# A change to a kernel

A Trainium2 kernel in Tile for eight cores. Each change is traced through the code before it is run; then its result is given, and at the end why.

## The inputs

From the reference program:

~~~python
kernel_name = 'mk_adaln_d1_jaxref_r8_0be8da'
~~~

The reference program's inputs, by name, type and shape, before any split over the cores:

~~~text
L0_attn_x: bfloat16 [8, 512, 128]
L0_attn_pre_norm_w: bfloat16 [128]
L0_attn_conv_w: bfloat16 [128, 1, 4]
L0_attn_conv_b: bfloat16 [128]
L0_attn_w_a: bfloat16 [128, 128]
L0_attn_w_i: bfloat16 [128, 128]
L0_attn_w_v: bfloat16 [128, 128]
L0_attn_out_proj_w: bfloat16 [128, 128]
L0_attn_decay_bias: bfloat16 [128]
L0_attn_ffn_norm_w: bfloat16 [128]
L0_attn_w_gate_up: bfloat16 [1024, 128]
L0_attn_w_down: bfloat16 [128, 512]
L0_ffn_gamma: bfloat16 [128]
L0_ffn_beta: bfloat16 [128]
L0_ffn_Wr: bfloat16 [128, 8]
L0_ffn_br: bfloat16 [8]
L0_ffn_W1: bfloat16 [8, 128, 512]
L0_ffn_b1: bfloat16 [8, 512]
L0_ffn_W2: bfloat16 [8, 512, 128]
L0_ffn_b2: bfloat16 [8, 128]
L0_c: bfloat16 [8, 128]
L0_wmod: bfloat16 [128, 768]
~~~

## The kernel

This version passes the check below.

~~~python
from contextlib import ExitStack
from concourse import mybir
from concourse.masks import make_identity
from concourse.replica_groups import PhysicalAddress, get_dma_mask_from_physical, logical_to_physical_core_id
F32 = mybir.dt.float32
BF = mybir.dt.bfloat16
ALU = mybir.AluOpType
ACT = mybir.ActivationFunctionType
AX = mybir.AxisListType
ET = mybir.EngineType
ALL = ("core_a", "core_b", "hbm")
LNEXP = "natural_log_exp_and_others"
def input_shard_spec():
    return {"L0_attn_x": (ALL, None, None), "L0_c": (ALL, None)}
def kernel(tc, ins, outs):
    nc = tc.nc
    pe, act, dve, pool, sp = nc.tensor, nc.scalar, nc.vector, nc.gpsimd, nc.sync
    out = outs[0]
    g = lambda k: ins[k][(slice(None),) * len(ins[k].shape)]
    with ExitStack() as es:
        sb = es.enter_context(tc.sbuf_pool(name="sb", bufs=1))
        ps = es.enter_context(tc.psum_pool(name="ps", bufs=1))
        def S(shape, dt, name):
            return sb.tile(shape, dt, name=name)
        def bank(tag, bufs, shape=(128, 512), dt=F32):
            return ps.tile(list(shape), dt, name=tag, tag=tag, bufs=bufs)
        W = lambda: bank("w", 4)
        TR = lambda: bank("tr", 1, (128, 512), BF)
        HV = lambda t_, h: t_[:, 256 * h:256 * h + 256]
        es.enter_context(tc.manual_schedule(engines={ET.PE, ET.Activation, ET.DVE, ET.Pool, ET.SP}))
        def load(t_, src):
            sp.dma_start(out=t_, in_=src)
        def col(k):
            t_ = S([128, 1], BF, "c_" + k)
            src = g(k)
            load(t_[:], src.rearrange("a d -> d a") if len(src.shape) == 2 else src.rearrange("(d a) -> d a", a=1))
            return t_
        x_sb = S([128, 2, 2, 128], BF, "x_sb")
        xv = g("L0_attn_x")[0].rearrange("(h p j) d -> p h j d", p=128, j=2)
        load(x_sb[:, 0], xv[:, 0])
        load(x_sb[:, 1], xv[:, 1])
        cT = col("L0_c")
        wmod = S([128, 768], BF, "wmod")
        load(wmod[:, 0:256], g("L0_wmod")[:, 0:256])
        wq = S([128, 3, 128], BF, "wq")
        for i, k in enumerate(["L0_attn_w_v", "L0_attn_w_a", "L0_attn_w_i"]):
            load(wq[:, i, :], g(k))
        load(wmod[:, 256:768], g("L0_wmod")[:, 256:768])
        cw = S([128, 4], BF, "cw")
        load(cw[:], g("L0_attn_conv_w").rearrange("d a k -> d (a k)"))
        pnw = col("L0_attn_pre_norm_w")
        cvb = col("L0_attn_conv_b")
        dcb = col("L0_attn_decay_bias")
        wo = S([128, 128], BF, "wo")
        load(wo[:], g("L0_attn_out_proj_w"))
        wgu = S([128, 2, 4, 128], BF, "wgu")
        load(wgu[:], g("L0_attn_w_gate_up").rearrange("(h p c) d -> p h c d", h=2, c=4))
        fnw = col("L0_attn_ffn_norm_w")
        wd = S([128, 128, 4], BF, "wd")
        load(wd[:], g("L0_attn_w_down").rearrange("d (p c) -> d p c", c=4))
        w1 = S([128, 8, 128, 4], BF, "w1")
        w2 = S([128, 8, 4, 128], BF, "w2")
        b1 = S([128, 8, 4], BF, "b1")
        def load_w2(lo, hi):
            load(w2[:, lo:hi], g("L0_ffn_W2")[lo:hi].rearrange("e (p c) h -> p e c h", c=4))
        def load_w1(lo, hi):
            load(w1[:, lo:hi], g("L0_ffn_W1")[lo:hi].rearrange("e d (p c) -> d e p c", c=4))
        load_w2(0, 2)
        load(b1[:], g("L0_ffn_b1").rearrange("e (p c) -> p e c", c=4))
        bet = col("L0_ffn_beta")
        load_w1(0, 4)
        load_w1(4, 8)
        load_w2(2, 4)
        load_w2(4, 8)
        gam = col("L0_ffn_gamma")
        wr = S([128, 8], BF, "wr")
        load(wr[:], g("L0_ffn_Wr"))
        b2 = S([8, 128], BF, "b2")
        load(b2[:], g("L0_ffn_b2"))
        br = S([128, 8], BF, "br")
        load(br[:], g("L0_ffn_br").rearrange("(a e) -> a e", a=1).to_broadcast([128, 8]))
        act.preload_act_table_set(LNEXP)
        om = S([128, 128], BF, "om")
        dve.memset(om[:], 1.0 / 128)
        junk = S([128, 512], BF, "junk")
        dve.memset(junk[:], 0.0)
        ident = S([128, 128], BF, "ident")
        make_identity(nc, ident[:])
        identf = S([128, 128], F32, "identf")
        pool.tensor_copy(identf[:], ident[:])
        eln = S([128, 1], F32, "eln")
        dve.memset(eln[:], 1e-5)
        erm = S([128, 1], F32, "erm")
        dve.memset(erm[:], 1e-6)
        hnT = S([128, 515], BF, "hnT")
        dve.memset(hnT[:, 0:3], 0.0)
        tmask = S([32, 4], F32, "tmask")
        ones1 = S([1, 128], BF, "ones1")
        dve.memset(ones1[:], 1.0)
        onesc = S([128, 256], F32, "onesc")
        pool.memset(onesc[:], 1.0)
        dve.reduce_sum(tmask[:], identf[0:32, 0:32].rearrange("p (t e) -> p t e", t=4), axis=AX.X)
        rb1 = S([128, 8, 4], BF, "rb1")
        pieces = [(0, 2), (2, 4)]
        every = [S([128, 8, 128 * (b - a)], BF, f"every{a}") for a, b in pieces]
        osb = lambda t: next(ev[:, 0, 128 * (t - a):128 * (t - a) + 128] for ev, (a, b) in zip(every, pieces) if a <= t < b)
        for ev in every:
            pool.memset(ev[:, 1:8], 0.0)
        def warm(n, cols=256):
            t_ = bank("jk", 1)
            for _ in range(n):
                pe.matmul(t_[:, 0:cols], om[:], junk[:, 0:cols], start=True, stop=True)
        warm(12)
        xs = lambda h, j: x_sb[:, h, j, :]
        mv = S([128, 2, 2, 2], F32, "mv")
        st = S([128, 2, 2, 6], F32, "st")
        lnv = S([128, 2, 2], F32, "lnv")
        rs = S([128, 2, 2], F32, "rs")
        z = S([128, 2, 2, 128], F32, "z")
        ce_ = S([128, 1], F32, "ce_")
        sc_ = S([128, 1], BF, "sc_")
        mod = S([128, 6], F32, "mod")
        sa, ca, ga, sb_, cb, gb = [mod[:, i:i + 1] for i in range(6)]
        def stats(h):
            for j in range(2):
                dve.bn_stats(st[:, h, j, :], xs(h, j))
            for j in range(2):
                dve.bn_aggr(mv[:, h, j, :], st[:, h, j, :])
        def rstd(h):
            act.activation(lnv[:, h], mv[:, h, :, 1], ACT.Ln, bias=eln[:])
            act.activation(rs[:, h], lnv[:, h], ACT.Exp, scale=-0.5)
        hT = S([128, 512], F32, "hT")
        hb = S([128, 512], BF, "hb")
        sq = S([128, 512], BF, "sq")
        lnr = S([128, 512], F32, "lnr")
        R = S([128, 512], F32, "R")
        tj = lambda ap: ap.rearrange("d (p j) -> d j p", j=2)
        zps = [None, None]
        def znorm(h, j):
            dve.tensor_scalar(z[:, h, j], xs(h, j), mv[:, h, j, 0:1], rs[:, h, j:j + 1], op0=ALU.subtract, op1=ALU.mult)
        def ztr(h):
            zps[h] = W()
            for j in range(2):
                pe.transpose(zps[h][:, j * 128:(j + 1) * 128], z[:, h, j], identf[:])
        def hmod(h):
            dve.tensor_scalar(tj(HV(hT, h)), zps[h][:, 0:256].rearrange("d (j p) -> d j p", j=2), ca, sa, op0=ALU.mult, op1=ALU.add)
        def rms(h, src, dst, eps, lnt, Rt):
            mp_ = W()
            pe.matmul(mp_[:, 0:256], om[:], HV(dst, h), start=True, stop=True)
            act.activation(HV(lnt, h), mp_[:, 0:256], ACT.Ln, bias=eps[:])
            act.activation(HV(Rt, h), HV(lnt, h), ACT.Exp, scale=-0.5)
        stats(0)
        stats(1)
        act.activation(lnv[:, 0], mv[:, 0, :, 1], ACT.Ln, bias=eln[:])
        act.activation(ce_[:], cT[:], ACT.Exp, scale=-1.0)
        act.activation(rs[:, 0], lnv[:, 0], ACT.Exp, scale=-0.5)
        rstd(1)
        dve.tensor_scalar(ce_[:], ce_[:], 1.0, None, op0=ALU.add)
        znorm(0, 0)
        dve.reciprocal(ce_[:], ce_[:])
        znorm(0, 1)
        dve.tensor_tensor(sc_[:], ce_[:], cT[:], op=ALU.mult)
        znorm(1, 0)
        znorm(1, 1)
        xT = S([128, 512], BF, "xT")
        xtp = ps.tile([128, 512], BF, name="xo", tag="xo", bufs=2)
        for h in range(2):
            for j in range(2):
                pe.transpose(xtp[:, 256 * h + 128 * j:256 * h + 128 * j + 128], xs(h, j), ident[:])
        mp = W()
        mpb = bank("xo", 2)
        def modcol(i, o):
            one = i in (1, 4)
            pe.matmul(o, wmod[:, 128 * i:128 * i + 128], sc_[:], start=True, stop=not one)
            if one:
                pe.matmul(o, ones1[:], ones1[:, 0:1], start=False, stop=True)
        ztr(0)
        for i in range(2):
            modcol(i, mp[:, i:i + 1])
        dve.tensor_copy(mod[:, 0:2], mp[:, 0:2])
        wqp = TR()
        for j in range(3):
            pe.transpose(wqp[:, j * 128:(j + 1) * 128], wq[:, j, :], ident[:])
        ztr(1)
        hmod(0)
        hmod(1)
        for i in range(2, 6):
            modcol(i, mpb[:, i:i + 1])
        warm(5)
        wqT = S([128, 3, 128], BF, "wqT")
        act.copy(xT[:].rearrange("d (h p j) -> d h j p", h=2, j=2), xtp[:].rearrange("d (h j p) -> d h j p", h=2, j=2))
        act.copy(wqT[:].rearrange("p a b -> p (a b)"), wqp[:, 0:384])
        act.activation(HV(sq, 0), HV(hT, 0), ACT.Square)
        act.activation(HV(sq, 1), HV(hT, 1), ACT.Square)
        mp_ = [W(), W()]
        for h in range(2):
            pe.matmul(mp_[h][:, 0:256], om[:], HV(sq, h), start=True, stop=True)
            warm(2)
        act.activation(HV(lnr, 0), mp_[0][:, 0:256], ACT.Ln, bias=erm[:])
        act.activation(HV(lnr, 1), mp_[1][:, 0:256], ACT.Ln, bias=erm[:])
        act.activation(HV(R, 0), HV(lnr, 0), ACT.Exp, scale=-0.5)
        act.activation(HV(R, 1), HV(lnr, 1), ACT.Exp, scale=-0.5)
        act.preload_act_table_set("sigmoid_and_others")
        scw = S([128, 4], F32, "scw")
        dve.tensor_tensor(scw[:], cw[:], pnw[:].to_broadcast([128, 4]), op=ALU.mult)
        wk = S([128, 4, 3, 128], BF, "wk")
        def taps(k):
            dve.tensor_scalar(wk[:, k].rearrange("p a b -> p (a b)"), wqT[:].rearrange("p a b -> p (a b)"), scw[:, k:k + 1], None, op0=ALU.mult)
        dve.tensor_copy(mod[:, 2:6], mpb[:, 2:6])
        for k in range(4):
            taps(k)
        woT = S([128, 3, 128], BF, "woT")
        wot0 = bank("tr", 1)
        pe.matmul(wot0[:, 0:128], wo[:], ident[:], start=True, stop=True)
        dve.tensor_copy(woT[:, 0], wot0[:, 0:128])
        bias = S([128, 3], F32, "bias")
        bp = W()
        for j in range(3):
            pe.matmul(bp[:, j:j + 1], wqT[:, j, :], cvb[:], start=True, stop=True)
        warm(3)
        for h in range(2):
            dve.tensor_tensor(hnT[:, 3 + 256 * h:259 + 256 * h], HV(hT, h), HV(R, h), op=ALU.mult)
        Cm = S([128, 128], BF, "Cm")
        pool.tensor_tensor(Cm[:], ident[:], om[:], op=ALU.subtract)
        for h in range(2):
            pool.tensor_copy(HV(hb, h), HV(hT, h))
        sgn = S([128, 2], F32, "sgn")
        m2 = mod[:, 2:6:3]
        pool.tensor_scalar(sgn[:], m2, 0.0, 2.0, op0=ALU.is_ge, op1=ALU.mult)
        pool.tensor_scalar(sgn[:], sgn[:], -1.0, None, op0=ALU.add)
        pool.tensor_tensor(m2, m2, sgn[:], op=ALU.mult)
        pool.tensor_scalar(m2, m2, 0.25, None, op0=ALU.max)
        pool.tensor_tensor(m2, m2, sgn[:], op=ALU.mult)
        gbc = S([128, 2, 128], BF, "gbc")
        gs = S([128, 2], F32, "gs")
        pool.tensor_copy(gs[:, 0:1], gb)
        pool.tensor_tensor(gs[:, 1:2], gb, sb_, op=ALU.mult)
        gc = S([128, 1], F32, "gc")
        pool.tensor_tensor(gc[:], gb, cb, op=ALU.mult)
        sbc = S([128, 1], BF, "sbc")
        pool.tensor_copy(sbc[:], sb_)
        fnwf = S([128, 1], F32, "fnwf")
        pool.tensor_copy(fnwf[:], fnw[:])
        gamf = S([128, 1], F32, "gamf")
        betB = S([128, 128], BF, "betB")
        b1f = S([128, 8, 4], F32, "b1f")
        dga = S([128, 128], BF, "dga")
        dgaC = S([128, 128], BF, "dgaC")
        dve.tensor_copy(bias[:], bp[:, 0:3])
        dve.tensor_tensor(bias[:, 1:2], bias[:, 1:2], dcb[:], op=ALU.add)
        dve.tensor_scalar(dga[:], ident[:], ga, None, op0=ALU.mult)
        dve.tensor_scalar(dgaC[:], Cm[:], ga, None, op0=ALU.mult)
        dve.tensor_copy(gbc[:], gs[:].unsqueeze(2).to_broadcast([128, 2, 128]))
        a = S([128, 512], F32, "a")
        ig = S([128, 512], F32, "ig")
        iv = S([128, 512], F32, "iv")
        a2 = S([128, 512], F32, "a2")
        def gate(h, j, q, c0=0):
            for k in range(4):
                pe.matmul(q[:, c0:c0 + 256], wk[:, k, j, :], hnT[:, k + 256 * h:k + 256 * h + 256], start=(k == 0), stop=(k == 3))
            return q
        qa0 = gate(0, 1, W())
        qa1 = gate(1, 1, W())
        qi0 = gate(0, 2, W())
        qi1 = gate(1, 2, W())
        gp = bank("xo", 2)
        pe.matmul(gp[:, 0:128], gbc[:, 0], ident[:], start=True, stop=True)
        pe.matmul(gp[:, 128:256], gbc[:, 1], ident[:], start=True, stop=True)
        pe.matmul(gp[:, 256:257], Cm[:], sbc[:], start=True, stop=True)
        wop = bank("xo", 2)
        qv = bank("tr", 1)
        for h in range(2):
            gate(h, 0, qv, 256 * h)
        pe.matmul(wop[:, 0:128], wo[:], dgaC[:], start=True, stop=True)
        pe.matmul(wop[:, 128:256], wo[:], dga[:], start=True, stop=True)
        gpa = S([128, 257], BF, "gpa")
        gbb, sgb = gpa[:, 0:128], gpa[:, 128:256]
        csb = S([128, 1], F32, "csb")
        act.activation(HV(a, 0), qa0[:, 0:256], ACT.Sigmoid, bias=bias[:, 1:2])
        act.activation(HV(a, 1), qa1[:, 0:256], ACT.Sigmoid, bias=bias[:, 1:2])
        act.activation(HV(ig, 0), qi0[:, 0:256], ACT.Sigmoid, bias=bias[:, 2:3])
        act.activation(HV(ig, 1), qi1[:, 0:256], ACT.Sigmoid, bias=bias[:, 2:3])
        act.copy(gpa[:], gp[:, 0:257])
        act.copy(csb[:], gp[:, 256:257])
        act.preload_act_table_set("sqrt_and_others")
        ac = S([128, 512], F32, "ac")
        cd = S([128, 512], F32, "cd")
        w = S([128, 512], F32, "w_")
        s_ = S([128, 512], F32, "s_")
        rec = S([128, 512], BF, "rec")
        def decay(h):
            for n in range(4):
                if h == 0 and n % 2 == 0:
                    dve.tensor_scalar(HV(ac, n // 2), HV(a, n // 2), 1e-10, None, op0=ALU.max)
                c0 = 256 * h + 64 * n
                dve.tensor_tensor_scan(cd[:, c0:c0 + 64], ac[:, c0:c0 + 64], onesc[:, 0:64], 1e10, op0=ALU.mult, op1=ALU.mult)
        decay(0)
        decay(1)
        for h in range(2):
            pool.tensor_tensor(HV(a2, h), HV(a, h), HV(a, h), op=ALU.mult)
        for h in range(2):
            dve.scalar_tensor_tensor(HV(iv, h), HV(qv, h), bias[:, 0:1], HV(ig, h), op0=ALU.add, op1=ALU.mult)
        wguT = S([128, 2, 4, 128], BF, "wguT")
        wdT = S([128, 4, 128], BF, "wdT")
        wdTc = S([128, 4, 128], BF, "wdTc")
        wgp = [ps.tile([128, 512], BF, name="w", tag="w", bufs=4), ps.tile([128, 512], BF, name="xo", tag="xo", bufs=2)]
        wdp = bank("tr", 1)
        for hf in range(2):
            for c in range(4):
                pe.transpose(wgp[hf][:, c * 128:(c + 1) * 128], wgu[:, hf, c, :], ident[:])
        warm(4)
        for c in range(4):
            pe.matmul(wdp[:, c * 128:(c + 1) * 128], wd[:, :, c], dgaC[:], start=True, stop=True)
        for h in range(2):
            act.activation(HV(w, h), HV(a2, h), ACT.Sqrt, scale=-1.0, bias=1.0)
        act.copy(woT[:, 1:3].rearrange("p a b -> p (a b)"), wop[:, 0:256])
        act.copy(wdTc[:].rearrange("p a b -> p (a b)"), wdp[:])
        for h in range(2):
            dve.scalar_tensor_tensor(HV(cd, h), HV(cd, h), 1.0, HV(iv, h), op0=ALU.min, op1=ALU.mult)
        for h in range(2):
            dve.scalar_tensor_tensor(HV(s_, h), HV(w, h), 1e-4, HV(cd, h), op0=ALU.max, op1=ALU.mult)
        dve.tensor_tensor_scan(HV(rec, 0), HV(ac, 0), HV(s_, 0), 0.0, op0=ALU.mult, op1=ALU.add)
        dve.tensor_tensor_scan(HV(rec, 1), HV(ac, 1), HV(s_, 1), rec[:, 255:256], op0=ALU.mult, op1=ALU.add)
        Mcb = S([128, 128], BF, "Mcb")
        w2g = S([128, 8, 4, 128], BF, "w2g")
        def scale_w2(es):
            for e in es:
                pool.tensor_tensor(w2g[:, e], w2[:, e], gbb.unsqueeze(1).to_broadcast([128, 4, 128]), op=ALU.mult)
        scale_w2(range(1))
        pool.tensor_copy(betB[:], bet[:].to_broadcast([128, 128]))
        pool.tensor_scalar(rb1[:], b1[:], 0.0, None, op0=ALU.max)
        scale_w2(range(1, 6))
        pool.tensor_copy(gamf[:], gam[:])
        sq2 = S([128, 512], BF, "sq2")
        hn2T = S([128, 512], BF, "hn2T")
        x1s, m2, xos = [], [], []
        def xo_pre(h):
            xo = bank("xo", 2)
            xos.append(xo)
            pe.matmul(xo[:, 0:256], dgaC[:], HV(hb, h), start=True, stop=False)
            pe.matmul(xo[:, 0:256], Cm[:], HV(xT, h), start=False, stop=False)
            pe.matmul(xo[:, 0:256], woT[:, 1], HV(rec, h), start=False, stop=False)
        tk = lambda ap, h, j: tj(HV(ap, h))[:, j, :]
        bs = [None]
        def bs_mm(h, lhs, rhs, stop=False):
            for j in range(2):
                t = 2 * h + j
                pe.matmul(bs[0][:, t * 128:(t + 1) * 128], lhs(j), rhs(j), start=False, stop=stop)
        for h in range(2):
            x1s.append(W())
            m2.append(W())
            pe.matmul(x1s[h][:, 0:256], ident[:], HV(hb, h), start=True, stop=False)
        b1ps = bank("jk", 1)
        b1v = b1ps[:, 0:32].rearrange("p (a b) -> p a b", a=8)
        pe.matmul(b1v, ident[:], b1[:], start=True, stop=False)
        def b1mm(es):
            for e in es:
                for c in range(4):
                    pe.matmul(b1v[:, e, c:c + 1], w1[:, e, :, c], bet[:], start=False, stop=False)
        b1mm(range(5))
        wdp2 = bank("tr", 1)
        for c in range(4):
            pe.matmul(wdp2[:, c * 128:(c + 1) * 128], wd[:, :, c], dga[:], start=True, stop=True)
        b1mm(range(5, 6))
        act.copy(wdT[:].rearrange("p a b -> p (a b)"), wdp2[:])
        pe.matmul(x1s[0][:, 0:256], woT[:, 0], HV(rec, 0), start=False, stop=True)
        ces = [(e, c) for e in range(8) for c in range(4)]
        cp = bank("tr", 1)
        def cemm(n):
            for _ in range(n):
                e, c = ces.pop(0)
                pe.matmul(cp[:, e:e + 1], w2g[:, e, c, :], rb1[:, e, c:c + 1], start=(c == 0), stop=(c == 3))
        rt = S([128, 4], F32, "rt")
        x1c = S([128, 512], F32, "x1c")
        def rms2_stats(h):
            for c in range(2):
                k = 256 * h + 128 * c
                pe.matmul(m2[h][:, c:c + 1], sq2[:, k:k + 128], om[:, 0:1], start=True, stop=True)
            act.copy(HV(x1c, h), x1s[h][:, 0:256])
            act.activation(rt[:, 2 * h:2 * h + 2], m2[h][:, 0:2], ACT.Sqrt, bias=erm[:])
        def rms2_rows(h):
            dve.reciprocal(rt[:, 2 * h:2 * h + 2], rt[:, 2 * h:2 * h + 2])
            for c in range(2):
                pe.matmul(m2[h][:, 256 + 128 * c:384 + 128 * c], rt[:, 2 * h + c:2 * h + c + 1].to_broadcast([128, 128]), identf[:], start=True, stop=True)
        def rms2_apply(h):
            dve.tensor_tensor(HV(hn2T, h), HV(x1c, h), m2[h][:, 256:512], op=ALU.mult)
        act.activation(HV(sq2, 0), x1s[0][:, 0:256], ACT.Square)
        b1mm(range(6, 8))
        pe.matmul(b1ps[:, 0:32], ones1[:], junk[0:1, 0:32], start=False, stop=True)
        rms2_stats(0)
        act.copy(b1f[:], b1v)
        pe.matmul(x1s[1][:, 0:256], woT[:, 0], HV(rec, 1), start=False, stop=True)
        act.activation(HV(sq2, 1), x1s[1][:, 0:256], ACT.Square)
        xo_pre(0)
        rms2_stats(1)
        act.preload_act_table_set("silu_and_others")
        def wgu_ev(h):
            dve.tensor_scalar(wguT[:, h].rearrange("p a b -> p (a b)"), wgp[h][:], fnwf[:], None, op0=ALU.mult)
        wgu_ev(0)
        rms2_rows(0)
        wgu_ev(1)
        rms2_rows(1)
        rms2_apply(0)
        rms2_apply(1)
        dgc = S([128, 128], BF, "dgc")
        dve.tensor_scalar(dgc[:], ident[:], gc[:], None, op0=ALU.mult)
        dve.tensor_scalar(Mcb[:], Cm[:], cb, None, op0=ALU.mult)
        av = S([128, 4, 512], BF, "av")
        xcb = S([128, 512], BF, "xcb")
        sq3 = S([128, 512], BF, "sq3")
        lnr3 = S([128, 512], F32, "lnr3")
        R3 = S([128, 512], F32, "R3")
        zb = S([128, 512], BF, "zb")
        sq4 = S([128, 512], BF, "sq4")
        lnr4 = S([128, 512], F32, "lnr4")
        R4 = S([128, 512], F32, "R4")
        xnT = S([128, 512], BF, "xnT")
        hc, hd, m3, m4 = xos, [None, None], [None, None], [None, None]
        def b2_m3(h):
            m3[h] = W()
            pe.matmul(m3[h][:, 0:256], om[:], HV(sq3, h), start=True, stop=True)
        def b2_exp3(h):
            act.activation(HV(lnr3, h), m3[h][:, 0:256], ACT.Ln, bias=eln[:])
            act.activation(HV(R3, h), HV(lnr3, h), ACT.Exp, scale=-0.5)
        def b2_z(h):
            dve.tensor_tensor(HV(zb, h), hc[h][:, 0:256], HV(R3, h), op=ALU.mult)
            hd[h] = W()
            pe.matmul(hd[h][:, 0:256], Mcb[:], HV(zb, h), start=True, stop=True)
        def b2_m4(h):
            m4[h] = W()
            pe.matmul(m4[h][:, 0:256], om[:], HV(sq4, h), start=True, stop=True)
        def b2_exp4(h):
            act.activation(HV(lnr4, h), m4[h][:, 0:256], ACT.Ln, bias=eln[:])
            act.activation(HV(R4, h), HV(lnr4, h), ACT.Exp, scale=-0.5)
        slp = S([128, 2, 256], F32, "slp")
        def glu(h, c):
            gp = W()
            pe.matmul(gp[:, 0:256], wguT[:, 0, c, :], HV(hn2T, h), start=True, stop=True)
            pe.matmul(gp[:, 256:512], wguT[:, 1, c, :], HV(hn2T, h), start=True, stop=True)
            if (h, c) == (0, 0):
                act.activation(slp[:, 0], gp[:, 0:256], ACT.Silu)
                return gp
            sl = sb.tile([128, 256], F32, name="sl", tag="sl", bufs=4)
            act.activation(sl[:], gp[:, 0:256], ACT.Silu)
            if (h, c) == (1, 3):
                for k in range(4):
                    pe.matmul(xos[0][:, 0:256], wdTc[:, k, :], HV(av[:, k], 0), start=False, stop=(k == 3))
                dve.tensor_copy(HV(xcb, 0), xos[0][:, 0:256])
                dve.tensor_tensor(HV(sq3, 0), HV(xcb, 0), HV(xcb, 0), op=ALU.mult)
                b2_m3(0)
            dve.tensor_tensor(HV(av[:, c], h), sl[:], gp[:, 256:512], op=ALU.mult)
        gp0 = glu(0, 0)
        glu(0, 1)
        act.copy(slp[:, 1], gp0[:, 256:512])
        pool.tensor_tensor(HV(av[:, 0], 0), slp[:, 0], slp[:, 1], op=ALU.mult)
        glu(0, 2)
        glu(0, 3)
        glu(1, 0)
        xo_pre(1)
        glu(1, 1)
        cemm(4)
        glu(1, 2)
        cemm(4)
        glu(1, 3)
        bs[0] = bank("jk", 1)
        pe.matmul(bs[0][:].rearrange("p (a b) -> p a b", a=4), om[:], sgb.unsqueeze(1).to_broadcast([128, 4, 128]), start=True, stop=False)
        for h in range(2):
            bs_mm(h, lambda j: ident[:], lambda j: xs(h, j))
        scale_w2(range(6, 8))
        act.preload_act_table_set(LNEXP)
        def bs_av(h, c0, c1):
            for c in range(c0, c1):
                bs_mm(h, lambda j: tk(av[:, c], h, j), lambda j: wdT[:, c, :])
        for c in range(4):
            pe.matmul(xos[1][:, 0:256], wdTc[:, c, :], HV(av[:, c], 1), start=False, stop=(c == 3))
        bs_av(0, 0, 4)
        dve.tensor_copy(HV(xcb, 1), hc[1][:, 0:256])
        dve.tensor_tensor(HV(sq3, 1), HV(xcb, 1), HV(xcb, 1), op=ALU.mult)
        b2_m3(1)
        pe.matmul(cp[:, 48:56], betB[:], wr[:], start=True, stop=True)
        for h in range(2):
            bs_mm(h, lambda j: tk(hb, h, j), lambda j: dga[:])
            bs_mm(h, lambda j: tk(rec, h, j), lambda j: woT[:, 2])
        brb = S([128, 8], F32, "brb")
        b2_exp3(0)
        b2_exp3(1)
        ce = S([128, 8], F32, "ce")
        cb2 = S([128, 8], F32, "cb2")
        tot = S([128, 1], F32, "tot")
        ddT = S([128, 4, 8], F32, "ddT")
        xcg = S([128, 256], F32, "xcg")
        xc1 = S([128, 256], BF, "xc1")
        b2_z(0)
        act.activation(HV(sq4, 0), hd[0][:, 0:256], ACT.Square, bias=csb[:])
        dve.tensor_tensor(brb[:], cp[:, 48:56], br[:], op=ALU.add)
        bs_av(1, 0, 4)
        b2_m4(0)
        b2_z(1)
        pe.matmul(cp[:, 8:16], b2[:], ident[0:8, 0:8], start=True, stop=True)
        cemm(16)
        dve.tensor_scalar(xcg[:], hd[0][:, 0:256], csb[:], gamf[:], op0=ALU.add, op1=ALU.mult)
        b2_exp4(0)
        dve.tensor_scalar(xc1[:], hd[1][:, 0:256], csb[:], None, op0=ALU.add)
        dve.tensor_tensor(HV(sq4, 1), xc1[:], xc1[:], op=ALU.mult)
        for h in range(2):
            bs_mm(h, lambda j: tk(zb, h, j), lambda j: dgc[:])
        cemm(8)
        b2_m4(1)
        dve.tensor_tensor(HV(xnT, 0), xcg[:], HV(R4, 0), op=ALU.mult)
        b2_exp4(1)
        acc = S([128, 4, 128], F32, "acc")
        dd = S([32, 128], BF, "dd")
        ddd = S([32, 4, 128], BF, "ddd")
        lg = S([128, 4, 8], F32, "lg")
        t8 = S([128, 4, 8], F32, "t8")
        G = S([128, 4, 8], F32, "G")
        mk = S([128, 4, 8], F32, "mk")
        sm = S([128, 4], F32, "sm")
        GT = S([32, 128], BF, "GT")
        bc = lambda ap: ap.to_broadcast([128, 4, 8])
        lp = cp[:, 64:96]
        def logits(h):
            for j in range(2):
                t = 2 * h + j
                pe.matmul(lp[:, t * 8:t * 8 + 8], tk(xnT, h, j), wr[:], start=True, stop=True)
        def router(k):
            if k == 0:
                dve.tensor_tensor(lg[:], lp.rearrange("p (a b) -> p a b", a=4), brb[:].unsqueeze(1).to_broadcast([128, 4, 8]), op=ALU.add)
                for t in range(4):
                    dve.max(t8[:, t], lg[:, t])
            elif k == 1:
                dve.tensor_tensor(mk[:], lg[:], bc(t8[:, :, 1:2]), op=ALU.is_ge)
                dve.tensor_tensor(lg[:], lg[:], bc(t8[:, :, 0:1]), op=ALU.subtract)
            elif k == 2:
                act.activation(G[:], lg[:], ACT.Exp)
            elif k == 3:
                dve.reduce_sum(sm[:], G[:], axis=AX.X)
                dve.reciprocal(sm[:], sm[:])
                dve.tensor_tensor(G[:], G[:], mk[:], op=ALU.mult)
                dve.tensor_tensor(G[:], G[:], bc(sm[:].unsqueeze(2)), op=ALU.mult)
        h1s = {}
        def cols(hs):
            return (0, 512) if len(hs) == 2 else (256 * hs[0], 256 * hs[0] + 256)
        def up_(e, hs, on_dve=(2,), cs=range(4)):
            lo, hi = cols(hs)
            h1 = h1s[e] if e in h1s else sb.tile([128, 4, 512], BF, name="h1", tag="h1", bufs=4)
            for c in cs:
                q = W()
                pe.matmul(q[:, 0:hi - lo], w1[:, e, :, c], xnT[:, lo:hi], start=True, stop=True)
                if c in on_dve:
                    dve.tensor_scalar(h1[:, c, lo:hi], q[:, 0:hi - lo], b1f[:, e, c:c + 1], 0.0, op0=ALU.add, op1=ALU.max)
                else:
                    act.activation(h1[:, c, lo:hi], q[:, 0:hi - lo], ACT.Relu, bias=b1f[:, e, c:c + 1])
            h1s[e] = h1
        ys = {}
        def dn(e, ts, tag=None):
            h1 = h1s[e]
            if tag:
                ys[e] = bank(tag, 2 if tag == "xo" else 1)
            y = ys[e]
            for t in ts:
                for c in range(4):
                    pe.matmul(y[:, t * 128:(t + 1) * 128], tk(h1[:, c], t // 2, t % 2), w2g[:, e, c, :],
                              start=(c == 0), stop=(c == 3))
        def gating(e, hs):
            y = ys[e]
            for h in hs:
                for j in range(2):
                    t = 2 * h + j
                    dve.scalar_tensor_tensor(osb(t) if e == 7 else acc[:, t], y[:, t * 128:(t + 1) * 128], G[:, t, e:e + 1],
                                             acc[:, t], op0=ALU.mult, op1=ALU.add)
        H0, H1, HB = (0,), (1,), (0, 1)
        def gtr():
            gtp = cp[0:32, 256:384]
            pe.transpose(gtp, G[:].rearrange("p t e -> p (t e)"), identf[:])
            act.copy(GT[:], gtp)
        A, B = (0, 1), (2, 3)
        dve.tensor_copy(ce[:], cp[:, 0:8])
        dve.scalar_tensor_tensor(cb2[:], cp[:, 8:16], gb, ce[:], op0=ALU.mult, op1=ALU.add)
        up_(0, H0, (0,), (0, 2, 3))
        dve.scalar_tensor_tensor(HV(xnT, 1), xc1[:], gamf[:], HV(R4, 1), op0=ALU.mult, op1=ALU.mult)
        up_(0, H0, (1,), (1,))
        for _ in range(6):
            pe.matmul(cp[:, 384:512], om[:], junk[:, 0:128], start=True, stop=True)
        logits(0)
        dve.reduce_sum(tot[:], cb2[:], axis=AX.X)
        dve.tensor_scalar(ddT[:], ce[:].unsqueeze(1).to_broadcast([128, 4, 8]), -1.0, tot[:], op0=ALU.mult, op1=ALU.add)
        def up(e, cs, on_dve=()):
            up_(e, HB, on_dve, cs)
        up_(0, H1, (1,))
        logits(1)
        router(0)
        up(1, (0,))
        dn(0, (0,), "xo")
        up(1, (1,), (1,))
        dn(0, (1,))
        up(1, (2, 3))
        router(1)
        pe.transpose(cp[0:32, 128:256], ddT[:].rearrange("p t e -> p (t e)"), identf[:])
        dn(0, (2,))
        router(2)
        act.copy(dd[:], cp[0:32, 128:256])
        pool.tensor_tensor(ddd[:], dd[:].unsqueeze(1).to_broadcast([32, 4, 128]), tmask[:].unsqueeze(2).to_broadcast([32, 4, 128]), op=ALU.mult)
        up(2, (0,))
        dn(0, (3,))
        router(3)
        up(2, (1,), (1,))
        dn(1, (0,), "xo")
        up(2, (2,))
        dn(1, (1,))
        gtr()
        up(2, (3,), (3,))
        up(3, (0,))
        pe.matmul(bs[0][:], GT[:], ddd[:].rearrange("p a b -> p (a b)"), start=False, stop=True)
        act.copy(acc[:].rearrange("p a b -> p (a b)"), bs[0][:])
        todo = [(0, H0), (0, H1)]
        u_ = [(e, c) for e in range(3, 8) for c in range(4)][1:]
        d_ = [(e, t) for e in range(1, 5) for t in range(4)][2:]
        d_ += [(e, t) for h in range(2) for e in range(5, 8) for t in (2 * h, 2 * h + 1)]
        tag = iter(("jk", "xo", "xo", "tr", "jk", "xo", "xo", "tr", "jk"))
        def down_step():
            e, t = d_.pop(0)
            new = t == 0 or (e > 4 and t == 2)
            dn(e, (t,), next(tag) if new else None)
            if t == 3:
                todo.extend([(e, H1)] if e > 4 else [(e, H0), (e, H1)])
            elif e > 4 and t == 1:
                todo.append((e, H0))
        def gate_step():
            if todo:
                e, h = todo.pop(0)
                gating(e, h)
        k = 0
        while u_:
            for step in "UUDUD":
                if step == "U" and u_:
                    e, c = u_.pop(0)
                    k += 1
                    up(e, (c,), (c,) if k % 4 == 1 else ())
                    gate_step()
                elif step == "D":
                    down_step()
        while d_:
            down_step()
            gate_step()
        while todo:
            gate_step()
        with tc.collective(replica_groups=[list(range(8))], shared_outs=[ev[:, 1:8] for ev in every], sems=len(pieces)) as cc:
            for arm in tc.SwitchCoreId([ET.Pool], n=128):
                rank = arm.logical % 8
                first = arm.logical - rank
                pa = [PhysicalAddress.from_phys(logical_to_physical_core_id(first + k)) for k in range(8)]
                mask = [get_dma_mask_from_physical(pa[k].phys, pa[0].phys) if k else 0 for k in range(8)]
                for sem, ev in zip(cc.sems, every):
                    if rank:
                        cc.remote_dma(ev[:, rank], ev[:, 0], remote_sem=sem, pid=pa[0].pnc, routing_id=pa[0].rid, dma_engine_mask=mask[rank])
                    else:
                        cc.wait_entry_barrier(synchronizes=[ev[:, 1:8]])
                        cc.wait_inc(sem, sum(m.bit_count() for m in mask), acquire=[ev[:, 1:8]])
        for (a, b), ev in zip(pieces, every):
            for r0, r1 in ((0, 1), (1, 8)):
                sp.dma_start(out=out[r0:r1].rearrange("b (h p j) d -> p b h (j d)", h=2, j=2)[:, :, a // 2], in_=ev[:, r0:r1, :])
~~~

## The check

Each version is built for the chip and then run in the instruction-level simulator with its race detector on. The run must end, and the outputs must be finite and agree with the reference within bounds. A version can fail by a data race, a semaphore race, a deadlock, NaN or inf, wrong values, a read of memory that it has not written, or a refusal by the build. The simulator fills memory that was never written with NaN and refuses most reads of bytes that still belong to an earlier tile. Tile gives a tile its slot at its first write; tiles of one tag take their slots in the order in which the code first writes them, while other ready work may be reordered; a deadlock over slots is found when the kernel is built.

## Change 1, to the kernel above

~~~diff
--- before.py
+++ after.py
@@ -432,6 +432,9 @@
         def b2_exp4(h):
             act.activation(HV(lnr4, h), m4[h][:, 0:256], ACT.Ln, bias=eln[:])
             act.activation(HV(R4, h), HV(lnr4, h), ACT.Exp, scale=-0.5)
+        def xo_down(h, cs):
+            for c in cs:
+                pe.matmul(xos[h][:, 0:256], wdTc[:, c, :], HV(av[:, c], h), start=False, stop=(c == 3))
         slp = S([128, 2, 256], F32, "slp")
         def glu(h, c):
             gp = W()
@@ -443,11 +446,9 @@
             sl = sb.tile([128, 256], F32, name="sl", tag="sl", bufs=4)
             act.activation(sl[:], gp[:, 0:256], ACT.Silu)
             if (h, c) == (1, 3):
-                for k in range(4):
-                    pe.matmul(xos[0][:, 0:256], wdTc[:, k, :], HV(av[:, k], 0), start=False, stop=(k == 3))
+                xo_down(0, range(4))
                 dve.tensor_copy(HV(xcb, 0), xos[0][:, 0:256])
                 dve.tensor_tensor(HV(sq3, 0), HV(xcb, 0), HV(xcb, 0), op=ALU.mult)
-                b2_m3(0)
             dve.tensor_tensor(HV(av[:, c], h), sl[:], gp[:, 256:512], op=ALU.mult)
         gp0 = glu(0, 0)
         glu(0, 1)
@@ -471,16 +472,14 @@
         def bs_av(h, c0, c1):
             for c in range(c0, c1):
                 bs_mm(h, lambda j: tk(av[:, c], h, j), lambda j: wdT[:, c, :])
-        for c in range(4):
-            pe.matmul(xos[1][:, 0:256], wdTc[:, c, :], HV(av[:, c], 1), start=False, stop=(c == 3))
+        xo_down(1, range(3))
+        b2_m3(0)
+        xo_down(1, (3,))
         bs_av(0, 0, 4)
         dve.tensor_copy(HV(xcb, 1), hc[1][:, 0:256])
         dve.tensor_tensor(HV(sq3, 1), HV(xcb, 1), HV(xcb, 1), op=ALU.mult)
         b2_m3(1)
         pe.matmul(cp[:, 48:56], betB[:], wr[:], start=True, stop=True)
-        for h in range(2):
-            bs_mm(h, lambda j: tk(hb, h, j), lambda j: dga[:])
-            bs_mm(h, lambda j: tk(rec, h, j), lambda j: woT[:, 2])
         brb = S([128, 8], F32, "brb")
         b2_exp3(0)
         b2_exp3(1)
@@ -493,19 +492,22 @@
         b2_z(0)
         act.activation(HV(sq4, 0), hd[0][:, 0:256], ACT.Square, bias=csb[:])
         dve.tensor_tensor(brb[:], cp[:, 48:56], br[:], op=ALU.add)
-        bs_av(1, 0, 4)
+        for h in range(2):
+            bs_mm(h, lambda j: tk(hb, h, j), lambda j: dga[:])
+            bs_mm(h, lambda j: tk(rec, h, j), lambda j: woT[:, 2])
         b2_m4(0)
         b2_z(1)
         pe.matmul(cp[:, 8:16], b2[:], ident[0:8, 0:8], start=True, stop=True)
-        cemm(16)
+        bs_av(1, 0, 4)
+        cemm(8)
         dve.tensor_scalar(xcg[:], hd[0][:, 0:256], csb[:], gamf[:], op0=ALU.add, op1=ALU.mult)
         b2_exp4(0)
         dve.tensor_scalar(xc1[:], hd[1][:, 0:256], csb[:], None, op0=ALU.add)
         dve.tensor_tensor(HV(sq4, 1), xc1[:], xc1[:], op=ALU.mult)
         for h in range(2):
             bs_mm(h, lambda j: tk(zb, h, j), lambda j: dgc[:])
-        cemm(8)
         b2_m4(1)
+        cemm(16)
         dve.tensor_tensor(HV(xnT, 0), xcg[:], HV(R4, 0), op=ALU.mult)
         b2_exp4(1)
         acc = S([128, 4, 128], F32, "acc")
~~~

### Trace

1. Hunks in order.
 - New helper `xo_down(h, cs)`: matmuls from `wdTc` and `av` into `xos[h]` (tag "xo").
 - In `glu`, at (1,3): the inline loop becomes `xo_down(0, range(4))`, and `b2_m3(0)` (tag "w") leaves.
 - After `bs_av`'s definition: `xo_down(1, range(3))`, `b2_m3(0)`, `xo_down(1, (3,))` replace one loop. The `hb`/`rec` terms into `bs[0]` (tag "jk") leave this place.
 - Those terms take the place of `bs_av(1, 0, 4)`, which moves below the `cp[:, 8:16]` matmul. `cemm(16)` becomes `cemm(8)`, and the later `cemm(8)` becomes `cemm(16)` behind `b2_m4(1)` (`cp`, tag "tr").

2. Names. `xo_down` is defined before `glu` is called, and reads `xos`, `wdTc` and `av`, all bound by then. `xos[1]` is appended by `xo_pre(1)`, called between `glu(1, 0)` and `glu(1, 1)`, so it exists at `xo_down(1, range(3))`. The helper's `c` is its own local, so the product after it in `glu` still uses c=3. `bs_av` has its own loop variable too, and its lambdas run inside that iteration.

3. Does moving `b2_m3(0)` disturb the four "w" slots? The eight `glu` tiles come first. Both versions then first write m3[0], m3[1], hd[0], m4[0], hd[1], m4[1]. With slots four back, m3[0] reuses gp(1,0), m3[1] gp(1,1), hd[0] gp(1,2), m4[0] gp(1,3), hd[1] m3[0], m4[1] m3[1]. The gp tiles end with the DVE products, and the m3 tiles end with the Ln in `b2_exp3`, which ACT issues before the Square on hd[0]. No slot waits on a later owner.

4. Could PE and DVE now wait on each other? PE: gp(1,3), `xo_down(0)`, the sgb and x terms, `xo_down(1, range(3))`, m3[0], `xo_down(1, (3,))`. DVE: product (1,2), `xcb` half 0, `sq3` half 0, product (1,3). The first three need products (1,0) to (1,2), all ahead of the `xcb` copy, and that copy needs only `xo_down(0)`. m3[0] needs `sq3` half 0, and c=3 needs product (1,3), which itself needs only gp(1,3) and its Silu. The chain runs forward throughout.

5. Does m3[0] in the middle break the open xos[1] group? `pe.matmul(mp_[:, 0:256], om[:], HV(dst, h), start=True...` is the other helper; `b2_m3` likewise has start=True, but writes its own "w" tile. The Trainium skill's PSUM page states that a start clears the written-bits of only the bank × quadrants it touches. xos[1] is another tile, hence another bank, so c=3 still adds to the earlier terms.

6. Do the moved `bs` terms lose anything? The sgb matmul covers all 512 columns with start=True, and everything later has start=False until the `GT` matmul. The same sets appear: x, `bs_av(0)`, hb and rec, `bs_av(1)`, zb, then GT. Only their places among PE's other matmuls change, and only `act.copy(acc...` reads the bank, after GT. `rec`, `hb`, `woT[:, 2]` and `dga` are written long before.

7. `cp` has 32 ce steps: 4+4+8+16 = 32, as against 4+4+16+8. Each expert takes four, so every call ends on c=3: experts 0 and 1, then 2 and 3, then 4 to 7. The starts on `cp[:, 48:56]` and `cp[:, 8:16]` fall between whole groups, so no partial sum loses its bits; finished columns keep their data.

8. Readers of `cp`. `brb` reads 48:56 before the 8:16 matmul is written in program order, and Tile serializes the two engines on that bank. `dve.tensor_copy(ce[:], cp[:, 0:8])` stands after the last `cemm(16)` in the code, so it carries a dependency on it. Does that stall close a ring? `cemm(16)` needs `w2g` experts 4 to 7; Pool's `scale_w2(range(6, 8))` needs only `gbb`, `w2` and Pool's earlier work. Nothing there waits on DVE's `ce` copy.

9. Moving `b2_m4(1)` ahead of the cemm steps needs `sq4` half 1, made by DVE from hd[1] and `csb`; hd[1] is already queued on PE ahead of it. Then `up_(0, H0...` takes the slots of hd[0], m4[0], hd[1] and m4[1]; their readers (the Square on hd[0], xcg, both exp4 Ln, xc1) all precede it in the code.

10. Weighing: the change permutes PE work whose operands and slot order stay supplied. The riskiest access is c=3 into xos[1] after m3[0]'s start, closed by the separate banks in step 5. The forecast is a pass.

Verdict before the run: it passes the check (chance of passing: 95 in 100).

### Result

The version passed the check.

## Why change 1 passed

A near version read memory that it had not written, or went out of bounds:

~~~text
concourse.bass_interp.WorkerFailure: Worker process crashed during simulation: 1 (exit code 1), 2 (exit code 1), 3 (exit code 1), 4 (exit code 1), 5 (exit code 1), 6 (exit code 1), 7 (exit code 1), 8 (exit code 1)
Worker 1 raised RuntimeError: Attempt to read data for psum tensor tr_485 (id: 33) accessed memory that's potentially conflicting with
- tr_474 (line 26, id: 32)
(The other workers' errors are in this exception's `raised`, and on stderr.)
~~~

From that version to this one:

~~~diff
--- before.py
+++ after.py
@@ -507,6 +507,6 @@
         for h in range(2):
             bs_mm(h, lambda j: tk(zb, h, j), lambda j: dgc[:])
-        cemm(8)
         b2_m4(1)
+        cemm(16)
         dve.tensor_tensor(HV(xnT, 0), xcg[:], HV(R4, 0), op=ALU.mult)
         b2_exp4(1)
~~~

The place most easily broken is the count of `cemm` steps. `cp` takes the "tr" slot from `wdp2`, which wrote all 512 columns. `cemm` pops pairs from `ces` and writes column `e` only when that expert's turn comes. `dve.tensor_copy(ce[:], cp[:, 0:8])` then reads eight columns, so all 32 steps must have run. Here they are 4+4+8+16 = 32, and `cemm(16)` after `b2_m4(1)` writes columns 4 to 7 in whole groups of four.

The near version had `cemm(8)` in that place: 4+4+8+8 = 24 steps, experts 0 to 5. Columns 6 and 7 were never written by `cp` and still held the earlier tile's bytes. Its message, a read of psum tensor tr_485 conflicting with tr_474, fits `cp` after `wdp2`; the only read of `cp` that reaches columns 6 and 7 is the `ce` copy. The deciding rule is the stated check (bytes of an earlier tile may not be read), and the message shows it.

That diff also puts the call after `b2_m4(1)`. This order is free: `b2_m4(1)` writes its own "w" tile and needs only `sq4` and `om`, neither made by `cemm`. The move of the `bs` terms also holds, since every moved term accumulates with start=False after the sgb matmul and before `act.copy(acc...`.

On a chip. No chip run of this version is shown, and a pass in the simulator leaves that open.

The trace in hindsight. Step 7 decided it: it counted 4+4+8+16 = 32 and found that every call ends on c=3, and step 8 named the `ce` reader of columns 0 to 7. The recount gives the same numbers, including the "w" slots four back in step 3 and the four slots taken by `up_(0, H0...` in step 9. The pass shows, for the simulator, that the slot order of steps 3 and 9 and the waits of steps 4 and 8 end in no deadlock. What step 7 did not spell out is the consequence of a short count, stale bytes of `wdp2` in columns 6 and 7, which the near version shows.

To carry over. When a change splits or moves calls that drain a shared work list into a PSUM tile, add up the calls against the list's length and check that every column read later is written by that tile.
